# A change to a kernel

A Trainium2 kernel in raw Bass. Each change is traced through the code before it is run; then its result is given, and at the end why.

## The inputs

The reference program's inputs, by name, type and shape:

~~~text
x: float32 [3125, 64]
src: int32 [100000]
dst: int32 [100000]
edge_attr_64: float32 [100000, 64]
edge_type_8: int32 [100000]
edge_weight: float32 [100000]
L0_gnn_W0: float32 [64, 64]
L0_gnn_b0: float32 [64]
L0_gnn_a0: float32 [1, 128]
L0_gnn_ab0: float32 [1]
L0_gnn_W1: float32 [64, 64]
L0_gnn_b1: float32 [64]
L0_gnn_a1: float32 [1, 128]
L0_gnn_ab1: float32 [1]
L0_gnn_W2: float32 [64, 64]
L0_gnn_b2: float32 [64]
L0_gnn_a2: float32 [1, 128]
L0_gnn_ab2: float32 [1]
L1_gnn_u: float32 [16, 64]
L1_gnn_W1a: float32 [128, 128]
L1_gnn_b1a: float32 [128]
L1_gnn_W1b: float32 [128, 64]
L1_gnn_b1b: float32 [64]
L1_gnn_W2a: float32 [192, 128]
L1_gnn_b2a: float32 [128]
L1_gnn_W2b: float32 [128, 64]
L1_gnn_b2b: float32 [64]
L2_gnn_weight: float32 [8, 64, 64]
L2_gnn_self_loop_w: float32 [64, 64]
L3_gnn_W1p: float32 [128, 64]
L3_gnn_b1p: float32 [128]
L3_gnn_W1n: float32 [128, 64]
L3_gnn_b1n: float32 [128]
L3_gnn_W2p: float32 [64, 128]
L3_gnn_b2p: float32 [64]
L3_gnn_W2n: float32 [64, 128]
L3_gnn_b2n: float32 [64]
~~~

## The kernel

This version passes the check below. Parts that the changes do not touch are left out, as marked.

~~~python
import concourse.bass as bass
from concourse import mybir
from contextlib import ExitStack, contextmanager
FP32 = mybir.dt.float32
FP16 = mybir.dt.float16
BF16 = mybir.dt.bfloat16
UINT8 = mybir.dt.uint8
INT32 = mybir.dt.int32
INT16 = mybir.dt.int16
ALU = mybir.AluOpType
ACT = mybir.ActivationFunctionType
AX = mybir.AxisListType
P = 128
N = 3125
E = 100000
D = 64
H = 128
RELS = 8
TN = 125
NT = N // TN
NPAD = NT * P
ET = 784
EPAD = ET * P
# ... lines 24 to 48 left out
SHIFT_BLOCKS, BLOCK_GROUPS = 5, 5
MOVED_DENSE = (range(24), range(23), range(23))
WIN = 25
NWIN = N // WIN
GROUP_WIN = 5
GROUP = GROUP_WIN * WIN
NGROUP = N // GROUP
COLS = NT * WIN
PACK = 512
CUTS = (0, 512, 1536, 2048, N)
NQ = len(CUTS) - 1
# ... lines 60 to 62 left out
SLOPE = 0.01
# ... lines 64 to 76 left out
    row = lambda a: a.partition_broadcast(P)
# ... lines 78 to 103 left out
    def sem(name):
        held.append(nc.alloc_semaphore(f"{tag}_{name}"))
        return held[-1]
# ... lines 107 to 109 left out
class Chain:
    def __init__(self, eng, sem):
        self.eng, self.sem, self.n = eng, sem, 0
    def link(self, ins):
        self.n += 1
        ins.then_inc(self.sem, 1)
        self.eng.wait_ge(self.sem, self.n)
def bin_rows(b):
    row = lambda n: n // TN * P + n % TN
    first, last = row(b * SPAN), row(min(b * SPAN + SPAN, N) - 1)
# ... lines 120 to 124 left out
    first, end = bin_rows(b)
# ... lines 126 to 129 left out
    first, end = b * SPAN, min(b * SPAN + SPAN, N)
# ... lines 131 to 136 left out
        sb = self.sb
        self.x = sb("x", [P, NT, D])
        self.h = sb("h", [P, NT, D])
        self.acc = sb("acc", [P, NT, FIELD])
        self.ident = sb("ident", [P, P])
# ... lines 142 to 152 left out
        self.dinv = sb("dinv", [P, NT, 2])
        self.d_low = sb("d_low", [P, NT])
        self.per_node = sb("per_node", [P, 4, NT])
        self.var = sb("var", [P, NT, 2])
        self.std = sb("std", [P, NT, 2])
        self.ones = sb("ones", [P, P])
        self.z = sb("z", [P, NT, ZROW])
        self.table = sb("table", [P, NT, H])
# ... lines 161 to 163 left out
        self.weight = {}
        for name, rows, cols in WEIGHTS:
            self.weight[name] = sb("w_" + name, [rows, cols])
        self.psum = ctx.enter_context(nc.psum_tensor("psum", [P, 8, 512], FP32))
# ... lines 168 to 178 left out
        sb = self.sb
# ... lines 180 to 184 left out
    def sb(self, name, shape, dtype=FP32):
        return self.ctx.enter_context(self.nc.sbuf_tensor(name, shape, dtype))
# ... lines 187 to 193 left out
def score_weights(k, chain, out, product, layer):
    v = k.nc.vector
    chain.link(v.memset(out[:, :], 0.0))
    v.tensor_copy(out[0:D, 0:D], k.weight[f"W0{layer}"][:, :])
    v.memset(out[D:D + 1, D:D + 1], 1.0)
    chain.link(v.tensor_copy(out[D:D + 1, 0:D], k.weight[f"b_0{layer}"][D:D + 1, :]))
    for j, name in enumerate(("a_src", "a_dst")):
        chain.link(v.tensor_tensor(product[:, :], out[:, 0:D], k.weight[f"{name}{layer}"][0:D + 1, :], ALU.mult))
        chain.link(v.tensor_reduce(out[:, D + 1 + j:D + 2 + j], product[:, :], AX.X, ALU.add))
def edge_slots(k, att, meta, keys):
    nc, d = k.nc, k.dram
    with ExitStack() as ctx, semaphores(nc, "es") as sem:
        sb = lambda name, shape, dt=FP32: ctx.enter_context(nc.sbuf_tensor("es_" + name, shape, dt))
        loaded, made, step, pe_done = sem("loaded"), sem("made"), sem("step"), sem("pe_done")
# ... lines 208 to 219 left out
        low, high = sb("low", [rows, 7]), sb("high", [rows, 7])
# ... lines 221 to 234 left out
        ones = sb("ones", [P, ET])
        tails, carry, scratch = sb("tails", [P, NT]), sb("carry", [P, NT]), sb("scratch", [P, ET])
        below, link, diag = sb("below", [P, P]), sb("link", [P, P]), sb("diag", [P, P])
        row, prev = sb("row", [1, 2 * P]), sb("prev", [P, 1])
        total, before = sb("total", [P, 1]), sb("before", [P, 2])
# ... lines 240 to 243 left out
        RESULT, AT_ONCE = D + 3, 4
        w_first, w_score, x_turned = sb("w_first", [D + 1, RESULT]), sb("w_score", [D + 1, D]), sb("x_turned", [D + 1, AT_ONCE * P])
# ... lines 246 to 248 left out
        with nc.Block() as block:
# ... lines 250 to 267 left out
            def _(act):
# ... lines 269 to 272 left out
                act.dma_start(att.ends[0, :].rearrange("(p t) -> p t", t=7), low[:, :]).then_inc(ends_out, 16)
                act.dma_start(att.ends[1, :].rearrange("(p t) -> p t", t=7), high[:, :]).then_inc(ends_out, 16)
                act.wait_ge(ends_out, 32)
                act.dma_start(all_low[:, :], att.ends[0, :].partition_broadcast(P)).then_inc(ends_in, 16)
                act.dma_start(all_high[:, :], att.ends[1, :].partition_broadcast(P)).then_inc(ends_in, 16)
# ... lines 278 to 283 left out
                for n, tiles in enumerate(batches):
# ... lines 285 to 287 left out
                    cols = len(tiles) * P
                    nc.scalar.activation(x_turned[0:D, 0:cols], k.psum[0:D, 6, 0:cols], ACT.Copy).then_inc(x_copied, 1)
# ... lines 290 to 293 left out
                    nc.scalar.activation(k.d_low[:, at], got[:, :, D + 2], ACT.Copy).then_inc(z_taken, 1)
# ... lines 295 to 305 left out
            def _(pool):
                nc.gpsimd.memset(k.ident[:, :], 0.0).then_inc(corner, 1)
# ... lines 308 to 318 left out
                nc.gpsimd.iota(base_i[:, :], pattern=[[-COLS, NWIN]], base=0, channel_multiplier=0).then_inc(keys_made, 1)
# ... lines 320 to 331 left out
                nc.gpsimd.dma_start(ranges[:, 0:2, :], att.ranges.rearrange("(o a) b -> o a b", o=1)).then_inc(ranges_in, 16)
            @block.vector
            def _(dve):
# ... lines 335 to 352 left out
                v.tensor_reduce(high[:, :], dst_rows_f[:, :, :], AX.X, ALU.max).then_inc(ends_ready, 1)
# ... lines 354 to 403 left out
                dve.sem_inc(row_in, 1)
# ... lines 405 to 409 left out
                dve.sem_inc(row_in, 1)
# ... lines 411 to 414 left out
                v.tensor_scalar(diag[:, :], k.ident[:, :], top[:, 0:1], None, ALU.mult).then_inc(row_in, 1)
# ... lines 416 to 434 left out
                dve.sem_inc(row_in, 1)
# ... lines 436 to 453 left out
                dve.sem_inc(row_in, 1)
# ... lines 455 to 481 left out
            def _(pe):
                pe.wait_ge(row_in, 1)
                nc.tensor.transpose(ps_row, top[:, ET - 1:ET], k.ident[:, :]).then_inc(pe_done, 1)
                pe.wait_ge(row_in, 2)
                nc.tensor.matmul(ps_prev, row[:, 0:P], k.ones[0:1, 0:1], start=True, stop=True).then_inc(pe_done, 1)
                pe.wait_ge(row_in, 3)
                nc.tensor.matmul(ps_first, k.ones[:, :], diag[:, :], start=True, stop=True).then_inc(pe_done, 1)
# ... lines 489 to 505 left out
                nc.tensor.matmul(ps_all, k.ones[:, :], total[:, :], start=True, stop=True).then_inc(pe_done, 1)
# ... lines 507 to 533 left out
class Attention:
    def __init__(self, k, ctx, sem):
        nc = k.nc
        self.counts = nc.dram_tensor("edge_counts", (NPAD, NPAD), FP32, kind="Internal").ap()
        self.marks = nc.dram_tensor("edge_marks", (N, NPAD), UINT8, kind="Internal").ap()
        self.shift_rows = nc.dram_tensor("shift_rows", (SHIFT_BLOCKS, 2, N // SHIFT_BLOCKS), FP32, kind="Internal").ap()
# ... lines 540 to 550 stand in the diff
        sp.dma_start(self.marks_now[:, at, :], by_group[:, at, :]).then_inc(self.marks_in[y], 16)
class Keys:
    def __init__(self, k, ctx, sem):
        self.k = k
        rows = lambda j, a: a[0:D, :, :].rearrange("p t c -> p (t c)")[:, j * BATCH * P:(j + 1) * BATCH * P]
        self.attr = [rows(j, k.table) if j < 6 else rows(j - 6, k.h) for j in range(PRE_JOBS)]
        self.attr_in = [sem(f"attr_in{j}") for j in range(PRE_JOBS)]
        sb = lambda name, shape, dt=FP32: ctx.enter_context(k.nc.sbuf_tensor("keys_" + name, shape, dt))
        self.s, self.t = sb("s", [P, ET + PAD_TILES]), sb("t", [P, ET + PAD_TILES])
        self.base = sb("base", [P, NWIN])
        self.ramp, self.win_bounds = sb("ramp", [P, COLS], FP16), sb("win_bounds", [1, NWIN], INT32)
    def load_attr(self, queue, g, j):
        first = (g * PRE_JOBS + j) * (BATCH * P)
# ... lines 564 to 570 stand in the diff
        sem = ctx.enter_context(semaphores(nc, "bc"))
        lead_ready, lead_used = sem("lead_ready"), sem("lead_used")
        next_ready, next_used = sem("next_ready"), sem("next_used")
# ... lines 574 to 590 stand in the diff
        side_done, side_taken = sem("side_done"), sem("side_taken")
        scattered = [sem(f"scattered{j}") for j in range(DIRECT)]
        zero_out = sem("zero_out")
        MARK_CHUNKS = [(0, 4)] + [(x, x + 3) for x in range(4, NT, 3)]
        NMARK = len(MARK_CHUNKS)
        SIDE_AFTER = ((0, 4, 8), (1, 9, 10), (2, 5, 11), (6, 12, 13), (3, 7, 14, 15))
        SIDE_ORDER = [x for after in SIDE_AFTER for x in after]
        REC_ORDER = [x for x in SIDE_ORDER if x < PRE_JOBS]
# ... lines 599 to 605 stand in the diff
        def side_job(g, x):
            if g == 0:
                at = REC_ORDER.index(x)
                return at, 2 * PS_SETS + at % SIDE_BANKS
            at = SIDE_ORDER.index(x)
            job = g * SIDES + at + PRE_JOBS - SIDES
            return job, 2 * PS_SETS + job % SIDE_BANKS
        def last_marks(i):
            job = NGROUP * SIDES + i + PRE_JOBS - SIDES
            return job, 2 * PS_SETS + job % SIDE_BANKS
# ... lines 616 to 620 left out
        def block_count(eng):
            done = nc.alloc_registers("blocks", engines=(eng.engine,))
            nc.regs_mov(done, 1)
            return done, lambda: nc.snap(done, engines=(eng.engine,), min_val=1, max_val=1 + NWIN * ET // MORE)
        with nc.Block() as block:
            @block.vector
            def _(dve):
                v = nc.vector
                def one_hots(j, first, tiles, to_s, to_t, ready):
                    column = lambda a, at: a[:, bass.ds(at, 1)]
                    for u in range(tiles):
# ... lines 632 to 634 left out
                        last = v.tensor_scalar(to_s[:, u, :], ramp[:, :], column(key_s, t), column(base_s, j),
                                               ALU.subtract, ALU.is_equal)
                    last.then_inc(ready, 1)
                v.tensor_copy(ident[:, :], k.ident[:, :]).then_inc(ident_ready, 1)
                dve.sem_inc(more_used, 1)
                done, blocks = block_count(dve)
                for at in range(NWIN):
# ... lines 642 to 648 left out
                    one_hots(at, first + LEAD, NEXT, next_s[:, y, :, :], next_t[:, y, :, :], next_ready)
                    before = blocks()
                    with dve.Fori(0, steps) as i:
                        dve.wait_ge(more_used, before + i)
# ... lines 653 to 660 stand in the diff
                    for u in range(tiles):
                        for a, b in ((0, 512), (512, COLS)):
                            last = nc.tensor.matmul(ps[y][:, a:b], from_t[:, u, :], from_s[:, u, a:b],
                                                    start=start and u == 0, stop=True, skip_group_check=True)
                    last.then_inc(used, 1)
                def edge_products(g, j, mark_sum):
                    job, bank = side_job(g, j)
                    pe.wait_ge(attr_in[j], g * 16 + 16)
                    if job >= SIDE_BANKS:
                        pe.wait_ge(side_taken, job - SIDE_BANKS + 1)
                    for t in range(BATCH):
                        last = nc.tensor.matmul(k.psum[:, bank, t * P:(t + 1) * P], attr[j][:, t * P:(t + 1) * P],
                                                k.weight["W1a_edge"][:, :], start=t == 0, stop=True,
# ... lines 674 to 677 left out
                def turn_marks(g, i, job, bank, mark_sum=False):
                    a, b = MARK_CHUNKS[i]
                    pe.wait_ge(above_ready, g + 1)
                    pe.wait_ge(side_taken, job - SIDE_BANKS + 1)
# ... lines 682 to 689 left out
                for at in range(NWIN):
# ... lines 691 to 693 left out
                    if at >= PS_SETS:
                        pe.wait_ge(evacuated, at + 1 - PS_SETS)
                    z = at % 2
                    pe.wait_ge(lead_ready, at + 1)
                    products(y, LEAD, lead_s[z], lead_t[z], True, lead_used)
                    pe.wait_ge(next_ready, at + 1)
                    products(y, NEXT, next_s[:, z, :, :], next_t[:, z, :, :], False, next_used)
                    before = blocks()
                    with pe.Fori(0, steps) as i:
                        pe.wait_ge(more_ready, before + i)
                        pe.sem_inc(fence, 1)
                        products(y, MORE, more_s, more_t, False, more_used)
                    nc.regs_add(done, done, steps)
                    if not sides(g, w):
                        pe.wait_ge(more_used, before + steps)
                        pe.sem_inc(summed, 1)
                    for n, x in enumerate(sides(g, w)):
                        if x < PRE_JOBS:
# ... lines 712 to 719 stand in the diff
                    act.wait_ge(summed, g * GROUP_WIN + w + 1)
                    if w == 0 and g % 2 == 0 and g >= 4:
                        act.wait_ge(counts_out[g // 2 % 2], g // 4 * 16)
                        act.wait_ge(above_ready, g - 2)
                    nc.scalar.activation(count_cols(g)[:, :, w * WIN:(w + 1) * WIN],
                                         ps[(g * GROUP_WIN + w) % PS_SETS].rearrange("p (t c) -> p t c", c=WIN),
                                         ACT.Copy)\
                        .then_inc(evacuated, 1)
                def take_rec(g, j):
# ... lines 729 to 734 left out
                    nc.scalar.activation(rec[:, j, :, 0:H], k.psum[:, bank, :].rearrange("p (t c) -> p t c", c=P),
                                         ACT.Copy).then_inc(side_taken, 1)
# ... lines 737 to 739 left out
                def take_marks(g, i, job, bank):
                    a, b = MARK_CHUNKS[i]
                    if i == 0 and 0 < g < FIRST_HELD:
                        act.wait_ge(marks_out, g * 16)
                    if i == 0 and g == FIRST_HELD:
                        act.wait_ge(k.filled, 16 * (NCHUNK // FILL))
                    if i == 0 and g == NGROUP - 1:
                        act.wait_ge(marks_out, FIRST_HELD * 16)
                    act.wait_ge(side_done, job + 1)
                    marks = att.held.get(g, att.last_marks[:, :])
                    nc.scalar.activation(marks[:, a * P:b * P], k.psum[0:GROUP, bank, 0:(b - a) * P], ACT.Copy)\
                        .then_inc(side_taken, 1)
                def find_above(g):
                    act.wait_ge(evacuated, (g + 1) * GROUP_WIN)
                    nc.scalar.activation(above[:, :, :], count_cols(g), ACT.Sign).then_inc(above_ready, 1)
# ... lines 755 to 785 left out
            def _(sp):
                by_source = att.counts.rearrange("(t p) c -> p t c", p=P)
# ... lines 788 to 794 left out
                def store_marks(g):
                    sp.wait_ge(side_taken, (g + 1) * SIDES + PRE_JOBS if g < NGROUP - 1 else ALL_JOBS)
                    sp.dma_start(att.marks[g * GROUP:(g + 1) * GROUP, :], att.held.get(g, att.last_marks[:, :]))\
                        .then_inc(att.held_out if g in att.held else marks_out, 16)
                def store_counts(g):
# ... lines 800 to 806 stand in the diff
                        if g + 1 < NGROUP:
                            keys.load_attr(sp, g + 1, j)
                    if g:
                        store_marks(g - 1)
# ... lines 811 to 822 stand in the diff
    PER_BANK = 7
    BLOCK_NODES = BLOCK_GROUPS * GROUP
    blocks = [SHIFT_BLOCKS - 1, *range(SHIFT_BLOCKS - 1)] if layer == 0 else list(range(SHIFT_BLOCKS))
    groups = [g for y in blocks for g in range(y * BLOCK_GROUPS, (y + 1) * BLOCK_GROUPS)]
    with ExitStack() as ctx, semaphores(nc, tag) as sem:
        sb = lambda name, shape, dt=FP32: ctx.enter_context(nc.sbuf_tensor(f"{tag}_{name}", shape, dt))
        shift_1 = k.table[:, :, :].rearrange("p t c -> p (t c)")
        shift_2 = k.big[:, :, :].rearrange("p t c -> p (t c)")
        marks, marks_in, staged = att.marks_now, att.marks_in, att.staged
        s_all = k.psum_cols(0, GROUP, NPAD)
        s_max, e_top, e_max = (sb(n, [GROUP, NGROUP]) for n in ("s_max", "e_top", "e_max"))
        shifts = sb("shifts", [P, SHIFT_BLOCKS, 2, BLOCK_GROUPS])
        shifts_t = sb("shifts_t", [2 * BLOCK_GROUPS, SHIFT_BLOCKS, P])
# ... lines 836 to 841 stand in the diff
        least_in, least_out, scored, spread = sem("least_in"), sem("least_out"), sem("scored"), sem("spread")
        marks_used, step = sem("marks_used"), sem("step")
        shifts_made, shifts_turned, shifts_copied = sem("shifts_made"), sem("shifts_turned"), sem("shifts_copied")
# ... lines 845 to 851 left out
        RESULT = D + 1 if last_layer else D + 3
        w_next, w_ready = sb("w_next", [D + 1, D + 3]), sem("w_ready")
        w_score, floor = sb("w_score", [D + 1, D]), sb("floor", [D + 1, 1])
        z_ready = sem("z_ready")
        node_tiles = [[t for t in range(NT) if a < (t + 1) * TN <= b] for a, b in zip(CUTS, CUTS[1:])]
        LAST_HALF = 5 * BANK
        def back(s, c):
            return (s, c - 2) if c >= 2 else (s - 1, c + NQ - 2)
        with nc.Block() as block:
            @block.sync
            def _(sp):
                def load_counts(s, c):
                    sp.dma_start(counts[:, chunk[c]], att.counts[s * P:(s + 1) * P, chunk[c]]).then_inc(counts_in[c], 16)
                late = range(NGROUP // MARK_LOADS) if layer == 0 else ()
                for y in late:
                    if y == FIRST_HELD // MARK_LOADS:
                        sp.wait_ge(att.held_out, 16 * (NGROUP - FIRST_HELD))
# ... lines 869 to 874 stand in the diff
                    staged.load(sp)
                for s in range(NT):
                    for c in range(NQ):
                        if c == 1 and s in MOVED_DENSE[layer]:
# ... lines 879 to 883 left out
            def _(dve):
                v, chain = nc.vector, Chain(dve, step)
                for sm in (raised, masked, used):
                    dve.sem_inc(sm, NQ)
                if layer:
                    share, s, d = k.dinv[:, :, 0], k.per_node[:, 1, :], k.per_node[:, 2, :]
                    chain.link(v.tensor_scalar(share, k.acc[:, :, D], 1e-30, None, ALU.max))
                    chain.link(v.reciprocal(share, share))
# ... lines 892 to 921 stand in the diff
                    if layer == 1 and g == FIRST_HELD:
# ... lines 923 to 932 stand in the diff
                        dve.wait_ge(marks_used, n + 1)
                        chain.link(v.tensor_tensor(e_top[:, at], s_max[:, at], d_group, ALU.add))
                        chain.link(v.scalar_tensor_tensor(e_max[:, at], e_top[:, at], SLOPE, e_top[:, at], ALU.mult, ALU.max))
                        v.tensor_tensor(shifts[0:GROUP, y, 0, :], d_group, e_max[:, at], ALU.subtract)
                        v.scalar_tensor_tensor(shifts[0:GROUP, y, 1, :], d_group, SLOPE, e_max[:, at],
                                               ALU.mult, ALU.subtract).then_inc(shifts_made, 1)
                def top(s, c):
                    cols = chunk[c]
                    dve.wait_ge(masked, s * NQ + c + 1)
                    v.scalar_tensor_tensor(tops[:, cols], shift_1[:, cols], s_rest[:, s:s + 1], shift_2[:, cols],
                                           ALU.add, ALU.max).then_inc(topped, 1)
                def mask(s, c):
                    cols = chunk[c]
# ... lines 946 to 948 left out
                    v.scalar_tensor_tensor(probs[:, cols], tops[:, cols], 1.0, counts[:, cols], ALU.min, ALU.mult)\
# ... lines 950 to 969 left out
                for b in range(0, NT, PER_BANK):
                    dve.wait_ge(turned, b // PER_BANK + 1)
# ... lines 972 to 975 left out
            def _(act):
                def exponentials(s, c):
                    act.wait_ge(topped, s * NQ + c + 1)
                    cols = chunk[c]
                    nc.scalar.activation(tops[:, cols], tops[:, cols], ACT.Exp, bias=s_low[:, s:s + 1])\
                        .then_inc(raised, 1)
                def take_sums(c):
                    act.wait_ge(used, (NT - 1) * NQ + c + 1 + NQ)
                    cols = slice(CUTS[c], LAST_HALF if c == NQ - 1 else CUTS[c + 1])
                    if last_layer:
                        nc.scalar.activation(sums_t[:, cols], sums[:, cols], ACT.Copy).then_inc(sums_taken, 1)
# ... lines 987 to 990 left out
                if layer == 0:
                    act.wait_ge(att.held_out, 16 * (NGROUP - FIRST_HELD))
                for n, y in enumerate(blocks):
# ... lines 994 to 997 left out
                    act.dma_start(att.shift_rows[y, :, :].rearrange("a (g p) -> (a g) p", p=GROUP), shifts_t[:, y, 0:GROUP])\
                        .then_inc(rows_out, 16)
                    act.wait_ge(rows_out, 16 * (n + 1))
                    for to, row in ((shift_1, 0), (shift_2, 1)):
                        act.dma_start(to[:, y * BLOCK_NODES:(y + 1) * BLOCK_NODES],
                                      att.shift_rows[y, row, :].partition_broadcast(P)).then_inc(shifts_in[y], 16)
                if not last_layer:
                    act.wait_ge(w_ready, 1)
# ... lines 1006 to 1011 left out
            def _(pool):
                for _ in range(MOVED_SEARCH[layer] + len(MOVED_DENSE[layer])):
                    staged.scatter(pool)
                if last_layer:
# ... lines 1016 to 1031 stand in the diff
                        pe.wait_ge(shifts_copied, n)
                    nc.tensor.transpose(k.psum[0:2 * BLOCK_GROUPS, 7, 0:P],
                                        shifts[:, y, :, :].rearrange("p a g -> p (a g)"), k.ident[:, :])\
                        .then_inc(shifts_turned, 1)
# ... lines 1036 to 1042 left out
                def finish(c):
# ... lines 1044 to 1046 left out
                    for t in node_tiles[c]:
                        at = (t % PER_BANK) * RESULT
                        to, tile = k.psum[0:TN, t // PER_BANK, at:at + RESULT], sums_t[:, t * TN:(t + 1) * TN]
# ... lines 1050 to 1055 left out
                if layer:
                    pe.wait_ge(z_ready, 1)
# ... lines 1058 to 1063 left out
def over_columns(a, count):
    return a.unsqueeze(2).broadcast_to([a.shape[0], a.shape[1], count])
# ... lines 1066 to 1071 left out
def edge_pass(k, tag, kind, pieces, table, width, cols, sem, ring, aside=None, act_aside=None):
# ... lines 1073 to 1075 left out
    DST_SLOTS, MSG_SLOTS, SUM_SLOTS, HOT_SLOTS = 4, 4, 3, Ring.HOT_SLOTS
# ... lines 1077 to 1083 left out
    with ExitStack() as ctx:
        sb = lambda name, shape, dt=FP32: ctx.enter_context(nc.sbuf_tensor(f"{tag}_{name}", shape, dt))
        described, spelled, hot_made, looked_up = sem("described"), sem("spelled"), sem("hot_made"), sem("looked_up")
        rows_taken, msg_made, dst_made = sem("rows_taken"), sem("msg_made"), sem("dst_made")
        added, evacuated, step = sem("added"), sem("evacuated"), sem("step")
# ... lines 1089 to 1127 left out
        with nc.Block() as block:
            @block.sync
            def _(sp):
                def place(j):
                    sp.wait_ge(evacuated, j + 1)
# ... lines 1133 to 1136 left out
                def place_last():
                    sp.wait_ge(evacuated, NTRIPLE)
# ... lines 1139 to 1175 left out
                with sp.Fori(0, left_count) as i:
                    sp.wait_ge(left_hot, i + 1)
                    sp.wait_ge(left_msg, i + 1)
                    sp.sem_inc(fence, 1)
                    sp.dma_start(left_rec[:, :], k.slots[bass.ds(i * P + LEFT + P, P), :]).then_inc(left_in, 16)
            @block.gpsimd
            def _(pool):
# ... lines 1183 to 1197 left out
                with pool.Fori(0, left_count) as i:
                    pool.wait_ge(left_idx, i + 2)
                    pool.sem_inc(fence, 1)
# ... lines 1201 to 1203 left out
                    pool.sem_inc(fence, 1)
            @block.vector
            def _(dve):
                v, chain = nc.vector, Chain(dve, step)
                def describe(b):
# ... lines 1209 to 1219 left out
                    v.tensor_tensor(k.slot_lo[:, at], got[:, :, H + 3], first, ALU.subtract).then_inc(described, 1)
# ... lines 1221 to 1262 left out
                def left_message(i):
                    taken = 0
                    def link(ins):
                        nonlocal taken
                        taken += 1
                        ins.then_inc(left_step, 1)
                        dve.wait_ge(left_step, i * LEFT_STEPS + taken)
                        dve.sem_inc(fence, 1)
# ... lines 1271 to 1274 left out
                    dve.sem_inc(fence, 1)
# ... lines 1276 to 1307 left out
                with dve.Fori(0, left_count) as i:
# ... lines 1309 to 1311 left out
                    dve.sem_inc(fence, 1)
                    for b in range(LEFT_BANKS):
                        if b == 3:
                            dve.wait_ge(left_in, i * 16 + 32)
                            dve.sem_inc(fence, 1)
                            left_number()
                        dve.wait_ge(left_sum, i * LEFT_BANKS + b + 1)
                        dve.sem_inc(fence, 1)
# ... lines 1320 to 1329 left out
                    dve.sem_inc(fence, 1)
            @block.scalar
            def _(act):
# ... lines 1333 to 1351 left out
                def evacuate(j):
# ... lines 1353 to 1355 left out
                    nc.scalar.activation(totals[:, j % 2, :, :], sum_bank(j), ACT.Copy).then_inc(evacuated, 1)
# ... lines 1357 to 1368 left out
                if act_aside:
                    terms = act_aside(nc.scalar)
                    if FETCHES:
                        terms.then_inc(terms_made, 1)
                        act.wait_ge(terms_made, 1)
                        act.dma_start(k.term_rows.rearrange("(t p) f -> p t f", p=P), k.table[:, :, :]).then_inc(terms_in, 16)
# ... lines 1375 to 1387 left out
                act.wait_ge(evacuated, NTRIPLE)
# ... lines 1389 to 1391 left out
            def _(pe):
# ... lines 1393 to 1415 left out
                def add_up(c):
# ... lines 1417 to 1421 left out
                    if i == 0 and j >= 2:
                        pe.wait_ge(evacuated, j - 1)
# ... lines 1424 to 1436 left out
                with pe.Fori(0, left_count) as i:
                    pe.wait_ge(left_hot, i + 1)
                    pe.wait_ge(left_msg, i + 1)
                    pe.sem_inc(fence, 1)
                    main = min(left_cols, H)
                    for t in range(NT):
                        if t // 4 == 6 and t % 4 == 0:
                            pe.wait_ge(evacuated, NTRIPLE)
# ... lines 1445 to 1461 left out
def relation_pass(k, pieces, sem, ring):
    nc, tag = k.nc, "rp"
    SRC_SLOTS, HOT_SLOTS, MSG_UNITS, GROUP_UNITS, PAIR = Ring.HOT_SLOTS, 18, 9, 3, 2
# ... lines 1465 to 1481 left out
    with ExitStack() as ctx:
        sb = lambda name, shape, dt=FP32: ctx.enter_context(nc.sbuf_tensor(f"{tag}_{name}", shape, dt))
        looked_up, rows_taken, dst_made, added = sem("looked_up"), sem("rows_taken"), sem("dst_made"), sem("added")
        sums_taken, multiplied, evacuated, step = sem("sums_taken"), sem("multiplied"), sem("evacuated"), sem("step")
# ... lines 1486 to 1526 left out
        with nc.Block() as block:
            @block.sync
            def _(sp):
                def place(j):
                    sp.wait_ge(evacuated, j + 1)
                    for to, source in placing(j):
                        sp.dma_start(to, source).then_inc(placed[j % 2], 16)
                def place_last():
                    sp.wait_ge(evacuated, NTRIPLE)
# ... lines 1536 to 1551 left out
                with sp.Fori(0, left_count) as i:
                    sp.wait_ge(left_hot, i + 1)
                    sp.wait_ge(left_msg, i + 1)
                    sp.sem_inc(fence, 1)
                    sp.dma_start(left_rec[:, :], k.slots[bass.ds(i * P + LEFT + P, P), :]).then_inc(left_in, 16)
            @block.gpsimd
            def _(pool):
# ... lines 1559 to 1572 left out
                with pool.Fori(0, left_count) as i:
                    pool.wait_ge(left_idx, i + 2)
                    pool.sem_inc(fence, 1)
# ... lines 1576 to 1578 left out
                    pool.sem_inc(fence, 1)
            @block.vector
            def _(dve):
# ... lines 1582 to 1589 left out
                def left_message(i):
                    taken = 0
                    def link(ins):
                        nonlocal taken
                        taken += 1
                        ins.then_inc(left_step, 1)
                        dve.wait_ge(left_step, i * LEFT_STEPS + taken)
                        dve.sem_inc(fence, 1)
                    dve.wait_ge(left_turned, i + 1)
                    dve.sem_inc(fence, 1)
# ... lines 1600 to 1605 left out
                    dve.sem_inc(fence, 1)
# ... lines 1607 to 1623 left out
                with dve.Fori(0, left_count) as i:
# ... lines 1625 to 1627 left out
                    dve.sem_inc(fence, 1)
                    for b in range(LEFT_BANKS):
                        if b == 3:
                            dve.wait_ge(left_in, i * 16 + 32)
                            dve.sem_inc(fence, 1)
                            left_number()
                        dve.wait_ge(left_sum, i * LEFT_BANKS + b + 1)
                        dve.sem_inc(fence, 1)
# ... lines 1636 to 1641 left out
                    dve.sem_inc(fence, 1)
            @block.scalar
            def _(act):
# ... lines 1645 to 1663 left out
                def evacuate(j):
# ... lines 1665 to 1667 left out
                    nc.scalar.activation(totals[:, j % 2, :, :],
                                         k.psum[0:SPAN, 7, 0:SLOTS * D].rearrange("p (s c) -> p s c", c=D), ACT.Copy)\
                        .then_inc(evacuated, 1)
# ... lines 1671 to 1681 left out
                act.wait_ge(evacuated, NTRIPLE)
# ... lines 1683 to 1685 left out
            def _(pe):
# ... lines 1687 to 1718 left out
                def multiply(j):
                    pe.wait_ge(sums_taken, (j + 1) * 2)
                    if j >= 1:
                        pe.wait_ge(evacuated, j)
# ... lines 1723 to 1741 left out
                with pe.Fori(0, left_count) as i:
                    pe.wait_ge(left_rows, i * 16 + 16)
                    pe.sem_inc(fence, 1)
                    nc.tensor.transpose(k.psum[0:D, 0, 0:P], left_row[:, :], k.ident[:, :]).then_inc(left_turned, 1)
                    pe.wait_ge(left_copied, i + 1)
                    pe.sem_inc(fence, 1)
# ... lines 1748 to 1750 left out
                    pe.wait_ge(evacuated, NTRIPLE)
                    pe.sem_inc(fence, 1)
# ... lines 1753 to 1762 left out
class StepPhase:
    def __init__(self, k, tag):
        self.k, self.tag = k, tag
        self.inputs, self.w_out, self.mid_bias, self.cols = [], None, None, 0
        self.before = self.prepare = self.complete = self.take = self.finish = None
# ... lines 1768 to 1774 left out
    def build(self, signal):
# ... lines 1776 to 1787 left out
        with ExitStack() as ctx:
            sem = lambda name: signal(f"{tag}_{name}")
            step, staged, turned, copied = sem("step"), sem("staged"), sem("turned"), sem("copied")
# ... lines 1791 to 1819 left out
            with nc.Block() as block:
                @block.vector
                def _(dve):
# ... lines 1823 to 1825 left out
                    for n in range(SLOTS_ALL):
# ... lines 1827 to 1841 left out
                        if self.value and 0 <= i < NSTEP:
                            dve.wait_ge(cast_first, i + 1)
                            v.tensor_tensor(self.rest(i), self.value(i), self.parts(i)[0], ALU.subtract).then_inc(rest_made, 1)
# ... lines 1845 to 1851 left out
                def _(pe):
# ... lines 1853 to 1884 left out
                    if self.fold:
                        nc.tensor.matmul(k.psum[:, 7, 0:1], k.weight["W2a_u"][:, :], k.weight["c_u"][:, :],
                                         start=True, stop=True).then_inc(fold_sum, 1)
                        nc.tensor.transpose(k.psum[0:D, 6, 0:H], k.weight["W1b"][:, :], k.ident[:, :]).then_inc(fold_sum, 1)
# ... lines 1889 to 1971 left out
def norm_sums(phase, chain, i, signal):
    k, v, at = phase.k, phase.k.nc.vector, phase.steps(i)
    mean, spread, h, square = k.per_node[:, 0, at], k.per_node[:, 1, at], k.h[:, at, :], k.big[:, at, 0:D]
# ... lines 1975 to 1979 left out
    v.tensor_scalar(k.var[:, at, 0], spread, 1.0 / D, EPS, ALU.mult, ALU.add).then_inc(signal, 1)
def norm_rows(phase, chain, i):
    k, v, at = phase.k, phase.k.nc.vector, phase.steps(i)
    spread = k.per_node[:, 1, at]
    chain.link(v.reciprocal(spread, k.std[:, at, 0]))
    return v.tensor_tensor(k.x[:, at, :], k.h[:, at, :], over_columns(spread, D), ALU.mult)
class Ring:
    FIRST_RECORDS, RECORD_LOADS, HOT_SLOTS = 3, 5, 8
    def __init__(self, k, ctx, sem, tag, edges=False, hot_cols=None):
        sb = lambda name, shape, dt=FP32: ctx.enter_context(k.nc.sbuf_tensor(f"{tag}_{name}", shape, dt))
# ... lines 1990 to 1999 left out
        first, at = b * FILL * SLOTS * P, b % self.RECORD_LOADS
# ... lines 2001 to 2003 left out
    def load_hot(self, sp, c):
        at, cols = c % self.HOT_SLOTS, self.hot_cols(c)
        sp.dma_start(self.hot_src[:, at, 0:cols], self.k.hot_rows[c, :, 0:cols]).then_inc(self.hot_io[at], 16)
# ... lines 2007 to 2025 left out
    phase.inputs, phase.w_out, phase.cols = [(lambda t: k.x[:, t, :], D, None)], k.weight["W1a_node"][:, :], H
# ... lines 2027 to 2039 left out
    phase.before, phase.prepare, phase.take = before, prepare, take
# ... lines 2041 to 2049 left out
    phase.w_out, phase.cols, phase.mid_bias, phase.fold = k.weight["W2b"][:, :], D, k.per_node[:, 3, 1:2], True
# ... lines 2051 to 2070 left out
    phase.before, phase.pool_prepare, phase.take = before, pool_prepare, take
# ... lines 2072 to 2080 left out
    phase.inputs, phase.w_out, phase.cols = [(lambda t: k.x[:, t, :], D, None)], k.weight["Wself"][:, :], D
# ... lines 2082 to 2100 left out
    phase.before, phase.take, phase.loads = before, take, loads
# ... lines 2102 to 2116 left out
    phase.w_out, phase.cols, phase.mid_bias = k.weight["W3b"][:, :], H, k.per_node[:, 3, 1:2]
# ... lines 2118 to 2126 left out
    phase.before, phase.take = before, take
# ... lines 2128 to 2146 left out
    phase.before, phase.take = before, take
# ... lines 2148 to 2155 left out
for layer in range(3):
# ... lines 2157 to 2166 left out
def program(nc, dram, out):
    with ExitStack() as ctx:
        k = Program(nc, ctx, dram)
        with ExitStack() as marked, semaphores(nc, "mk") as mark_sem:
            att = Attention(k, marked, mark_sem)
# ... lines 2172 to 2177 left out
            with nc.sbuf_tensor("marks_now", [GROUP, NGROUP, NPAD], UINT8) as att.marks_now, semaphores(nc, "am") as sem:
# ... lines 2179 to 2183 left out
        with nc.sbuf_tensor("edge_pieces", [P, NT, 3, FIELD], BF16) as pieces, ExitStack() as held, semaphores(nc, "ep") as sem:
# ... lines 2185 to 2190 left out
        with nc.sbuf_tensor("node_pieces", [P, NT, 3, D], BF16) as pieces, ExitStack() as held, semaphores(nc, "rp") as sem:
# ... lines 2192 to 2194 left out
        with nc.sbuf_tensor("near_pieces", [P, NT, 3, D + 2], BF16) as pieces, ExitStack() as held, semaphores(nc, "sp") as sem:
            ring = Ring(k, held, sem, "sp", hot_cols=looked_columns("near"))
# ... lines 2197 to 2203 left out
            edge_pass(k, "sp", "near", pieces, k.near_rows, D + 2, H, sem, ring, act_aside=far_terms)
        with nc.sbuf_tensor("far_pieces", [P, NT, 3, H], BF16) as pieces, ExitStack() as held, semaphores(nc, "sq") as sem:
# ... lines 2206 to 2210 left out
def layout(inputs):
# ... lines 2212 to 2225 left out
    spread = np.arange(EPAD - E, dtype=a["src"].dtype) % NT * TN
# ... lines 2227 to 2255 left out
~~~

## The check

Each version is built for the chip and then run in the instruction-level simulator with its race detector on. The run must end, and the outputs must be finite and agree with the reference within bounds. A version can fail by a data race, a semaphore race, a deadlock, NaN or inf, wrong values, a read of memory that it has not written, or a refusal by the build. The simulator fills memory that was never written with NaN and refuses most reads of bytes that still belong to an earlier tile.

## Change 1, to the kernel above

~~~diff
--- before.py
+++ after.py
@@ -540,11 +540,14 @@
         self.ends = nc.dram_tensor("tile_ends", (2, ET), FP32, kind="Internal").ap()
         self.marks_in, self.marks_now = [], None
         self.marks_out, self.held_out = sem("marks_out"), sem("held_out")
+        self.counts_out = [sem("counts_out0"), sem("counts_out1")]
         self.last_marks = ctx.enter_context(nc.sbuf_tensor("last_marks", [GROUP, NPAD], UINT8))
         in_big = k.big[0:GROUP, :, :].rearrange("p t c -> p (t c)").bitcast(UINT8)
         self.held = {g: in_big[:, n * NPAD:(n + 1) * NPAD] for n, g in enumerate(range(FIRST_HELD, NGROUP - 1))}
         self.held[NGROUP - 1] = self.last_marks[:, :]
         self.ranges = nc.dram_tensor("tile_ranges", (2, NWIN), FP32, kind="Internal").ap()
+    def wait_counts(self, engine, y):
+        engine.wait_ge(self.counts_out[y], 16 * len(range(y, (NGROUP + 1) // 2, 2)))
     def load_marks(self, sp, y):
         by_group = self.marks.rearrange("(g p) c -> p g c", p=GROUP)
         at = slice(y * MARK_LOADS, (y + 1) * MARK_LOADS)
@@ -564,7 +567,8 @@
         queue.dma_start(self.attr[j], self.k.dram["edge_attr_64"][:, first:first + BATCH * P]).then_inc(self.attr_in[j], 16)
 def build_counts(k, att, meta, keys):
     nc = k.nc
-    PS_SETS, SIDE_BANKS = 2, 4
+    PS_SETS, SIDE_BANKS, LEAST_BANK = 2, 4, 3
+    SPREAD_FIRST = 12
     with ExitStack() as ctx:
         sb = lambda name, shape, dt=FP32: ctx.enter_context(nc.sbuf_tensor("bc_" + name, shape, dt))
         key_s, key_t, base_s, ramp, win_bounds = keys.s, keys.t, keys.base, keys.ramp, keys.win_bounds
@@ -574,17 +578,19 @@
         more_ready, more_used = sem("more_ready"), sem("more_used")
         summed, evacuated, above_ready, fence = sem("summed"), sem("evacuated"), sem("above_ready"), sem("fence")
         ident_ready = sem("ident_ready")
-        counts_out, marks_out = [sem("counts_out0"), sem("counts_out1")], att.marks_out
+        counts_out, marks_out = att.counts_out, att.marks_out
+        least_in, least_out, scored, step = sem("least_in"), sem("least_out"), sem("scored"), sem("step")
         early = k.acc[:, :, :].rearrange("p t c -> p (t c)").bitcast(FP16)
         FIRST = LEAD * (COLS + P)
         lead_s = [early[:, y * FIRST:y * FIRST + LEAD * COLS].rearrange("p (u c) -> p u c", c=COLS) for y in range(2)]
         lead_t = [early[:, y * FIRST + LEAD * COLS:(y + 1) * FIRST].rearrange("p (u c) -> p u c", c=P) for y in range(2)]
         next_s, next_t = sb("next_s", [P, 2, NEXT, COLS], FP16), sb("next_t", [P, 2, NEXT, P], FP16)
         more_s, more_t = sb("more_s", [P, MORE, COLS], FP16), sb("more_t", [P, MORE, P], FP16)
-        counts, above = sb("counts", [P, 2, NT, 2 * GROUP]), sb("above", [P, NT, GROUP], FP16)
+        above = sb("above", [P, NT, GROUP], FP16)
         ident = sb("ident", [P, P], FP16)
         ps = [k.psum_cols(2 * y, P, COLS) for y in range(PS_SETS)]
         rec = sb("rec", [P, PRE_JOBS, BATCH, REC])
+        counts = sb("counts", [P, 2, NT, 2 * GROUP])
         attr, attr_in = keys.attr, keys.attr_in
         direct_made, staged_made = sem("direct_made"), sem("staged_made")
         rec_out = [sem(f"rec_out{j}") for j in range(STAGED)]
@@ -599,7 +605,7 @@
         SIDES = len(SIDE_ORDER)
         def count_cols(g):
             first = g % 2 * GROUP
-            return counts[:, g // 2 % 2, :, first:first + GROUP]
+            return counts[:, 1 - g // 2 % 2, :, first:first + GROUP]
         ALL_JOBS = NGROUP * SIDES + PRE_JOBS - SIDES + NMARK
         def sides(g, w):
             return [x for x in SIDE_AFTER[w] if x < PRE_JOBS or g > 0]
@@ -653,8 +659,17 @@
                         dve.sem_inc(fence, 1)
                         one_hots(at, first + (i * MORE + LEAD + NEXT), MORE, more_s, more_t, more_ready)
                     nc.regs_add(done, done, steps)
+                chain, s, low = Chain(dve, step), k.z[:, :, D + 1], k.per_node[:, 0, 2:3]
+                v.tensor_reduce(k.per_node[:, 0, 0:1], s, AX.X, ALU.min).then_inc(least_in, 1)
                 dve.wait_ge(lead_used, NWIN)
                 v.memset(k.acc[:, :, :], 0.0)
+                dve.wait_ge(least_out, 1)
+                v.tensor_reduce(k.per_node[0:1, 0, 1:2], k.psum[0:1, LEAST_BANK, 0:P], AX.X, ALU.min).then_inc(least_in, 1)
+                dve.wait_ge(least_out, 2)
+                chain.link(v.tensor_scalar(low, k.psum[:, LEAST_BANK, 256:257], -1.0, None, ALU.add))
+                v.tensor_scalar(s, s, low, None, ALU.subtract).then_inc(scored, 1)
+                chain.link(v.tensor_scalar(k.d_low[:, :], k.d_low[:, :], k.weight["b_att0"][:, :], low, ALU.add, ALU.add))
+                dve.wait_ge(scored, 1)
             @block.tensor
             def _(pe):
                 def products(y, tiles, from_s, from_t, start, used):
@@ -712,8 +727,19 @@
                             edge_products(g, x, n == 0)
                         else:
                             turn_marks(g - 1, x - PRE_JOBS, *side_job(g, x), n == 0)
+                pe.wait_ge(least_in, 1)
+                pe.wait_ge(evacuated, NWIN)
+                nc.tensor.transpose(k.psum[0:1, LEAST_BANK, 0:P], k.per_node[:, 0, 0:1], k.ident[:, :]).then_inc(least_out, 1)
+                pe.wait_ge(least_in, 2)
+                nc.tensor.matmul(k.psum[:, LEAST_BANK, 256:257], k.ones[0:1, :], k.per_node[0:1, 0, 1:2],
+                                 start=True, stop=True).then_inc(least_out, 1)
+                pe.wait_ge(scored, 1)
+                spread_scores(k, range(SPREAD_FIRST))
                 for i in range(NMARK):
                     turn_marks(NGROUP - 1, i, *last_marks(i))
+                spread_scores(k, range(SPREAD_FIRST, 8 * PS_SETS))
+                pe.wait_ge(side_taken, ALL_JOBS)
+                spread_scores(k, range(8 * PS_SETS, NT))
             @block.scalar
             def _(act):
                 def take_window(g, w):
@@ -800,7 +826,7 @@
                     sp.wait_ge(evacuated, (g + 1) * GROUP_WIN)
                     y, first = g // 2 % 2, g // 2 * 2 * GROUP
                     cols = (g + 1) * GROUP - first
-                    sp.dma_start(by_source[:, :, first:first + cols], counts[:, y, :, 0:cols]).then_inc(counts_out[y], 16)
+                    sp.dma_start(by_source[:, :, first:first + cols], counts[:, 1 - y, :, 0:cols]).then_inc(counts_out[y], 16)
                 for g in range(NGROUP):
                     for j in REC_ORDER:
                         store_rec(g, j)
@@ -811,12 +837,15 @@
                     if g % 2 or g == NGROUP - 1:
                         store_counts(g)
                 store_marks(NGROUP - 1)
-                pairs = (NGROUP + 1) // 2
-                for y in range(2):
-                    sp.wait_ge(counts_out[y], 16 * len(range(y, pairs, 2)))
+                att.wait_counts(sp, 1)
                 sp.wait_ge(marks_out, 16 * FIRST_HELD)
                 for j in range(STAGED):
                     sp.wait_ge(rec_out[j], 16 * NGROUP)
+def spread_scores(k, tiles):
+    for t in tiles:
+        last = k.nc.tensor.transpose(k.psum[:, t // 4, t % 4 * P:t % 4 * P + P],
+                                     k.z[:, t, D + 1:D + 2].broadcast_to([P, P]), k.ident[:, :])
+    return last
 def attention_layer(k, layer, att):
     nc = k.nc
     tag, last_layer = f"a{layer}", layer == 2
@@ -836,6 +865,7 @@
         s_low, s_rest = sb("s_low", [P, NT]), sb("s_rest", [P, NT])
         counts, probs = sb("counts", [P, N]), sb("probs", [P, N])
         tops = sb("tops", [P, NPAD])
+        early_product = k.table[0:GROUP, :, :].rearrange("p t c -> p (t c)")
         products = (tops[0:GROUP, :], k.acc[0:GROUP, :, :].rearrange("p t c -> p (t c)")[:, 0:NPAD])
         nodes_of = lambda a: a.rearrange("p (t c) -> p t c", c=P)[:, :, 0:TN]
         chunk = [slice(a, b) for a, b in zip(CUTS, CUTS[1:])]
@@ -869,6 +899,7 @@
                     att.load_marks(sp, y)
                     if y:
                         staged.load(sp)
+                att.wait_counts(sp, 0)
                 for c in range(NQ):
                     load_counts(0, c)
                 for _ in range(MOVED_SEARCH[layer] - len(late[1:])):
@@ -892,30 +923,31 @@
                     for j, to in enumerate((s, d)):
                         chain.link(v.tensor_tensor(to, k.acc[:, :, D + 1 + j], share, ALU.mult))
                     v.memset(k.z[:, :, D:D + 1], 1.0)
-                else:
-                    s, d = k.z[:, :, D + 1], k.d_low[:, :]
-                v.tensor_reduce(k.per_node[:, 0, 0:1], s, AX.X, ALU.min).then_inc(least_in, 1)
-                dve.wait_ge(least_out, 1)
-                v.tensor_reduce(k.per_node[0:1, 0, 1:2], k.psum[0:1, 7, 0:P], AX.X, ALU.min).then_inc(least_in, 1)
-                dve.wait_ge(least_out, 2)
-                low = k.per_node[:, 0, 2:3]
-                chain.link(v.tensor_scalar(low, k.psum[:, 7, 256:257], -1.0, None, ALU.add))
-                v.tensor_scalar(k.z[:, :, D + 1], s, low, None, ALU.subtract).then_inc(scored, 1)
-                chain.link(v.tensor_scalar(k.d_low[:, :], d, k.weight[f"b_att{layer}"][:, :], low, ALU.add, ALU.add))
-                dve.wait_ge(scored, 1)
-                v.tensor_scalar(s_rest[:, :], k.z[:, :, D + 1], 1.0 - SLOPE, None, ALU.mult)
-                v.tensor_scalar(s_low[:, :], k.z[:, :, D + 1], SLOPE, None, ALU.mult)
-                v.memset(shifts[:, :, :, :], 0.0)
+                    v.tensor_reduce(k.per_node[:, 0, 0:1], s, AX.X, ALU.min).then_inc(least_in, 1)
+                    dve.wait_ge(least_out, 1)
+                    v.tensor_reduce(k.per_node[0:1, 0, 1:2], k.psum[0:1, 7, 0:P], AX.X, ALU.min).then_inc(least_in, 1)
+                    dve.wait_ge(least_out, 2)
+                    low = k.per_node[:, 0, 2:3]
+                    chain.link(v.tensor_scalar(low, k.psum[:, 7, 256:257], -1.0, None, ALU.add))
+                    v.tensor_scalar(k.z[:, :, D + 1], s, low, None, ALU.subtract).then_inc(scored, 1)
+                    chain.link(v.tensor_scalar(k.d_low[:, :], d, k.weight[f"b_att{layer}"][:, :], low, ALU.add, ALU.add))
+                    dve.wait_ge(scored, 1)
+                def prepare_dense():
+                    v.tensor_scalar(s_rest[:, :], k.z[:, :, D + 1], 1.0 - SLOPE, None, ALU.mult)
+                    v.tensor_scalar(s_low[:, :], k.z[:, :, D + 1], SLOPE, None, ALU.mult)
+                    v.memset(shifts[:, :, :, :], 0.0)
+                    if layer:
+                        v.tensor_tensor(k.z[:, :, 0:D], k.acc[:, :, 0:D], over_columns(k.dinv[:, :, 0], D), ALU.mult)\
+                            .then_inc(z_ready, 1)
+                        dve.wait_ge(z_ready, 1)
+                    if not last_layer:
+                        v.memset(floor[0:D, :], 0.0)
+                        v.memset(floor[D:D + 1, :], 1e-16)
+                        score_weights(k, chain, w_next, w_score, layer + 1)
+                        dve.sem_inc(w_ready, 1)
                 if layer:
-                    v.tensor_tensor(k.z[:, :, 0:D], k.acc[:, :, 0:D], over_columns(k.dinv[:, :, 0], D), ALU.mult)\
-                        .then_inc(z_ready, 1)
-                    dve.wait_ge(z_ready, 1)
-                if not last_layer:
-                    v.memset(floor[0:D, :], 0.0)
-                    v.memset(floor[D:D + 1, :], 1e-16)
-                    score_weights(k, chain, w_next, w_score, layer + 1)
-                    dve.sem_inc(w_ready, 1)
-                dve.wait_ge(spread, 1)
+                    prepare_dense()
+                    dve.wait_ge(spread, 1)
                 for n, g in enumerate(groups):
                     if layer == 0 and g < FIRST_HELD and g % MARK_LOADS == 0:
                         dve.wait_ge(marks_in[g // MARK_LOADS], 16)
@@ -923,10 +955,15 @@
                         dve.wait_ge(marks_in[g // MARK_LOADS], 16)
                     if n >= 2:
                         dve.wait_ge(marks_used, n - 1)
+                    if layer == 0 and n == BLOCK_GROUPS:
+                        att.wait_counts(dve, 0)
+                    unread = early_product if layer == 0 and n < BLOCK_GROUPS and n % 2 == 0 else products[n % 2]
                     group = att.held[g] if layer == 0 and g in att.held else marks[:, g, :]
-                    v.tensor_tensor_reduce(out=nodes_of(products[n % 2]), in0=nodes_of(group), in1=nodes_of(s_all),
+                    v.tensor_tensor_reduce(out=nodes_of(unread), in0=nodes_of(group), in1=nodes_of(s_all),
                                            scale=1.0, scalar=0.0, op0=ALU.mult, op1=ALU.max,
                                            accum_out=s_max[:, g:g + 1]).then_inc(marks_used, 1)
+                    if layer == 0 and n == 0:
+                        prepare_dense()
                     if g % BLOCK_GROUPS == BLOCK_GROUPS - 1:
                         y, at = g // BLOCK_GROUPS, slice(g + 1 - BLOCK_GROUPS, g + 1)
                         d_group = k.d_low[0:GROUP, at]
@@ -1016,16 +1053,14 @@
                     staged.finish(pool)
             @block.tensor
             def _(pe):
-                pe.wait_ge(least_in, 1)
-                nc.tensor.transpose(k.psum[0:1, 7, 0:P], k.per_node[:, 0, 0:1], k.ident[:, :]).then_inc(least_out, 1)
-                pe.wait_ge(least_in, 2)
-                nc.tensor.matmul(k.psum[:, 7, 256:257], k.ones[0:1, :], k.per_node[0:1, 0, 1:2],
-                                 start=True, stop=True).then_inc(least_out, 1)
-                pe.wait_ge(scored, 1)
-                for t in range(NT):
-                    last = nc.tensor.transpose(k.psum[:, t // 4, t % 4 * P:t % 4 * P + P],
-                                               k.z[:, t, D + 1:D + 2].broadcast_to([P, P]), k.ident[:, :])
-                last.then_inc(spread, 1)
+                if layer:
+                    pe.wait_ge(least_in, 1)
+                    nc.tensor.transpose(k.psum[0:1, 7, 0:P], k.per_node[:, 0, 0:1], k.ident[:, :]).then_inc(least_out, 1)
+                    pe.wait_ge(least_in, 2)
+                    nc.tensor.matmul(k.psum[:, 7, 256:257], k.ones[0:1, :], k.per_node[0:1, 0, 1:2],
+                                     start=True, stop=True).then_inc(least_out, 1)
+                    pe.wait_ge(scored, 1)
+                    spread_scores(k, range(NT)).then_inc(spread, 1)
                 for n, y in enumerate(blocks):
                     pe.wait_ge(shifts_made, n + 1)
                     if n:
~~~

### Trace

1. Hunks in order.
- `Attention` gains two `counts_out` semaphores and `wait_counts`.
- `build_counts` gets `LEAST_BANK = 3`, `SPREAD_FIRST = 12`, and semaphores `least_in`, `least_out`, `scored`, `step`. `counts` is allocated last.
- `count_cols` and `store_counts` take half `1 - y`.
- The vector tail shifts the scores of `k.z` and `k.d_low`.
- The tensor tail does the least-value products and 25 spread transposes in three parts.
- The final sync wait keeps only `wait_counts(sp, 1)`. `spread_scores` is new.
- `attention_layer` adds `early_product` in `k.table` and `wait_counts(sp, 0)` before `load_counts`. Its least/scored section becomes layer 1 and 2 only, and `prepare_dense` runs after the first group in layer 0. A vector wait is added at n == 5. The tensor prologue is only for `if layer`.

2. PSUM layout. COLS = 25*25 = 625, so `ps[0]` is banks 0-1 and `ps[1]` banks 2-3. Side banks are 4 to 7. `spread_scores` puts tile t in bank t // 4: tiles 0-11 in banks 0-2, 12-15 in bank 3, 16-24 in banks 4-6. In attention `s_all` is 3200 columns, which is banks 0-5 and 128 columns of bank 6. Tile 24 is bank 6, columns 0-127, so the layouts meet.

3. Does the first transpose into bank 3 hit a window still being copied? Windows 0 to 124 each give `evacuated` one. `pe.wait_ge(evacuated, NWIN)` asks for 125, so banks 0-3 have been read by the scalar engine. `find_above` reads SBUF counts, not PSUM.

4. Can that wait close a cycle? Window 124 needs `summed` at 125, given by the first side job after its products (`n == 0`). The tensor queue issues all of (3, 7, 14, 15) before the new wait. Those jobs wait on `side_taken` of earlier jobs, which the scalar engine serves from sums already marked. Up to `evacuated` 125 the scalar engine needs nothing from the new vector tail. The vector engine reaches `least_in` 1 after its own loop, whose `more_used` waits are met by products issued before the tail. No cycle appears.

5. The exchange over bank 3. Vector reduce gives `least_in` 1; tensor transposes `per_node[:, 0, 0:1]` to [1, 128], `least_out` 1; vector reduces it, `least_in` 2; matmul with K = 1, M = 128 writes column 256, `least_out` 2. The vector read of column 256 is closed by `chain.link`, and `scored` comes from a later instruction. The transposes wait on `scored`. Bank 3 is thus never touched by both engines at once. The vector instruction reads one PSUM tensor, which is legal.

6. Same-engine reads on the vector engine: `low` is used as a pointer scalar by the next instruction, which the Trainium skill's VectorE page calls stale without a semaphore. `chain.link` waits on `step` 1 first. Both scalars of the `d_low` instruction are fp32. `k.z` is rewritten in place at equal addresses. `b_att0` is read earlier than before; its load stands in left-out lines. `W00` and `a_src0` are needed earlier still, by `edge_slots`, but that does not prove the load of `b_att0`.

7. Side banks. NMARK = 8 (0-4, then 4,7,...,22), SIDES = 16, PRE_JOBS = 8. ALL_JOBS = 400 - 8 + 8 = 400. Last marks are jobs 392 to 399. `pe.wait_ge(side_taken, ALL_JOBS)` needs all 400 copies, the same total `store_marks(NGROUP - 1)` waits for. Only then are banks 4-6 overwritten. The wait follows issue of all eight `turn_marks`, so it can be met. Banks 0-2 are written while the scalar engine reads 4-7: different banks. Tiles 12-15 go to bank 3 after `scored`.

8. Halves of `counts`. Group 0: pair 0, y = 0, written in half 1, stored from half 1. Group 2: half 0 both ways. Group 4, w = 0: waits `counts_out[0]` at 16, the store of pair 0, again half 1. Group 24: pair 12, y = 0, `counts_out[0]` at 6*16 = 96, the first six stores. The swap is consistent. Final totals: y = 0 has 7 stores, 112; y = 1 has 6, 96; `wait_counts` computes 112 and 96.

9. One `counts` store can outlive the block: pair 12, from half 1 of `bc_counts`. Its DRAM result is read only by `load_counts`, all behind `att.wait_counts(sp, 0)`. The SBUF bytes it reads are free for new tensors. What is written before a wait on it? Among others, the mark loads, `s_max`, `e_top` and `e_max`, the small tensors of `prepare_dense` with `w_next`, `w_score` and `floor`, `shifts_t`, the odd products (in `k.acc`), and the even ones for n = 0, 2, 4. The even ones go to `k.table`, not `tops`. `tops` is first written at n = 6, after the n == 5 wait. `counts` is loaded behind the sync wait, and `probs` comes after the search.

10. Do the other early writes lie under half 1? `marks_now` takes 25*3200 = 80000 bytes; the small tensors follow, about 3.3 KB; then `counts` 12500, `probs` 12500, `tops` 12800. Half 1 is 25000 bytes, at the top of the old allocations, by the move and the swap. Its exact place depends on NEXT, MORE, BATCH, REC and the nesting of `Keys`, which are left out. If it lies between the small tensors and `w_next`, the three guarded tensors are all it touches. The printed lines neither show nor exclude an overlap with the rest.

11. Is `k.table` safe as scratch? In `build_counts` it holds edge attributes, read before the block ends. `shift_1` is the same memory: the first load into it needs `shifts_made` 1, which follows `dve.wait_ge(marks_used, n + 1)` at n = 4, value 5. All three early products are complete. From n = 5 on the choice returns to `products`. The shape is 25*128 columns, as `nodes_of` needs.

12. Removed waits in layer 0. No printed layer 0 instruction waits for `spread`, `scored` or `least_*`. `s`, `d` and `low` are used only under `if layer`. `z_ready` is waited for only `if layer`. `w_ready` still gets its increment in `prepare_dense`, ahead of the scalar wait. `shifts` is zeroed after n = 0 and first filled at n = 4, with chained instructions and waits between. `s_rest` and `s_low` are ready long before `top`. The vector read of `s_all` at n = 0 follows the tensor writes across the end of the block, as does its read of `last_marks` for group 24; the printed lines do not show the barrier itself.

13. Weighing: the semaphore totals, banks and order all agree, with no certain fault. The riskiest new access is the pair-12 store still reading old `counts` while attention fills reused bytes. It is closed for `tops` by `att.wait_counts(dve, 0)` at n == 5 together with `early_product`, and for `counts` by the sync wait. The residual danger is a race with `marks_now`, `s_max` or `w_next`, whose addresses cannot be formed. The forecast is a pass, with a data race as the likeliest alternative.

Verdict before the run: it passes the check (chance of passing: 71 in 100).

### Result

The version passed the check.

## Why change 1 passed

A near version failed with a data race:

~~~text
RaceCondition: Single-core race (core 0)
WRITE(a0_tops) without proper synchronization with prior op READ(bc_counts) that updates mk_counts_out0 to 112, but this WRITE only waited on mk_counts_out0 >= 96. The prior op is SDMA packets on HWDGE queue of SP (qSPDynamicHW) engines 0,1,2,3,4,5,6,7,8,9,10,11,12,13,14,15 (#395 on engine 0).
Prior Instruction I-26395 :  SP DMACopy wait:S[bc_evacuated]>=125 out=[dt.float32@edge_counts_set+3000:[[3200, 128], [409600, 25], [1, 125]]] in=[dt.float32@bc_counts_set+6250:[[12500, 128], [250, 25], [1, 125]]] queue=qSPDynamicHW mode=Copy oob_is_err=True cce_op=AluOpType.bypass single_packet=False ant_dge_precooked=True  update:S[mk_counts_out0]+=16
[cut]
~~~

From that version to this one:

~~~diff
--- before.py
+++ after.py
@@ -850,5 +850,5 @@
     nc = k.nc
     tag, last_layer = f"a{layer}", layer == 2
-    PER_BANK, LATE_LOAD = 7, 3
+    PER_BANK = 7
     BLOCK_NODES = BLOCK_GROUPS * GROUP
     blocks = [SHIFT_BLOCKS - 1, *range(SHIFT_BLOCKS - 1)] if layer == 0 else list(range(SHIFT_BLOCKS))
@@ -866,4 +866,5 @@
         counts, probs = sb("counts", [P, N]), sb("probs", [P, N])
         tops = sb("tops", [P, NPAD])
+        early_product = k.table[0:GROUP, :, :].rearrange("p t c -> p (t c)")
         products = (tops[0:GROUP, :], k.acc[0:GROUP, :, :].rearrange("p t c -> p (t c)")[:, 0:NPAD])
         nodes_of = lambda a: a.rearrange("p (t c) -> p t c", c=P)[:, :, 0:TN]
@@ -896,9 +897,8 @@
                     if y == FIRST_HELD // MARK_LOADS:
                         sp.wait_ge(att.held_out, 16 * (NGROUP - FIRST_HELD))
-                    if y == LATE_LOAD:
-                        att.wait_counts(sp, 0)
                     att.load_marks(sp, y)
                     if y:
                         staged.load(sp)
+                att.wait_counts(sp, 0)
                 for c in range(NQ):
                     load_counts(0, c)
@@ -956,6 +956,9 @@
                     if n >= 2:
                         dve.wait_ge(marks_used, n - 1)
+                    if layer == 0 and n == BLOCK_GROUPS:
+                        att.wait_counts(dve, 0)
+                    unread = early_product if layer == 0 and n < BLOCK_GROUPS and n % 2 == 0 else products[n % 2]
                     group = att.held[g] if layer == 0 and g in att.held else marks[:, g, :]
-                    v.tensor_tensor_reduce(out=nodes_of(products[n % 2]), in0=nodes_of(group), in1=nodes_of(s_all),
+                    v.tensor_tensor_reduce(out=nodes_of(unread), in0=nodes_of(group), in1=nodes_of(s_all),
                                            scale=1.0, scalar=0.0, op0=ALU.mult, op1=ALU.max,
                                            accum_out=s_max[:, g:g + 1]).then_inc(marks_used, 1)
~~~

The weak place is the handover of the old `bc_counts` bytes. The final sync wait of `build_counts` now covers only `counts_out[1]`, so the last pair's store on `counts_out[0]` may still be reading SBUF when attention starts. Seven stores take that semaphore to 112. The near message names this store: its source offset 6250 is 25*250, half 1.

The near version's first product went to `products[0]`, which is `tops`, with only 96 waited for. That equals the old `act.wait_ge(counts_out[g // 2 % 2], g // 4 * 16)` at g = 24, six stores.

Here `unread` sends n = 0, 2 and 4 to `early_product` in `k.table`. `att.wait_counts(dve, 0)` stands at n == 5, and `tops` is first written at n = 6. `att.wait_counts(sp, 0)` precedes `load_counts`, in place of the wait at `LATE_LOAD`. `k.table` is free: `shift_1` is loaded only after `shifts_made`, which follows `marks_used` at 5.

The deciding rule comes from the message: an engine's write over bytes that a DMA reads must stand behind that DMA's completion, and a wait on its semaphore for less than its full count (here 96 of 112) does not prove it. The skill page on DMA names the completion semaphore as the ordering that a kernel author has.

On a chip. No chip run of this version is shown, and a pass in the simulator leaves that open.

The trace in hindsight. The forecast was right. Step 9 decided it, finding the `counts` store that outlives its block and the n == 5 wait; step 8 had the totals of 112 and 96, and step 11 cleared `k.table`. Step 10 rested on left-out sizes. Its doubt, whether half 1 also reaches `marks_now`, `s_max` or `w_next`, is settled by the pass for the checker at these addresses only. Steps 6 and 12 left open the load of `b_att0` and the barrier at the block's end; the pass settles both for the checker.

To carry over. When a block's closing wait on a DMA store is moved into the next phase, list every write there that may reuse the store's SBUF source, on each engine, and check that it stands behind the full semaphore count or goes to other memory.
